# A change to a kernel

A Trainium2 kernel in Tile for eight cores. Each change is traced through the code before it is run; then its result is given, and at the end why.

## The inputs

From the reference program:

~~~python
kernel_name = 'mk_flamingo_gated_d1_seqx_r8_868bf6'
~~~

The reference program's inputs, by name, type and shape, before any split over the cores:

~~~text
x: bfloat16 [4, 256, 256]
ctx_512: bfloat16 [4, 256, 64]
g_xattn: bfloat16 [1]
g_ffn: bfloat16 [1]
L0_xattn_W_k: bfloat16 [64, 64]
L0_xattn_b_k: bfloat16 [64]
L0_xattn_ln_gamma: bfloat16 [256]
L0_xattn_ln_beta: bfloat16 [256]
L0_ffn_router_w: bfloat16 [256, 8]
L0_ffn_w1: bfloat16 [8, 256, 1024]
L0_ffn_w2: bfloat16 [8, 512, 256]
L0_ffn_w_gate: bfloat16 [256, 1024]
L0_ffn_w_up: bfloat16 [256, 1024]
L0_ffn_w_down: bfloat16 [1024, 256]
~~~

## The kernel

This version passes the check below.

~~~python
import concourse.bass as bass
import concourse.tile as tile
from concourse import mybir
from concourse.libnrt import PhysicalAddress, get_dma_mask_from_physical, logical_to_physical_core_id
BF = mybir.dt.bfloat16
F32 = mybir.dt.float32
I32 = mybir.dt.int32
ACT = mybir.ActivationFunctionType
ALU = mybir.AluOpType
AX = mybir.AxisListType
ENG = mybir.EngineType
C = 96
def input_shard_spec():
    batch = ("core_a", "core_b")
    return {
        "x": (batch, None, None),
        "ctx_512": (batch, None, None),
        "L0_ffn_w1": ("hbm", None, None),
        "L0_ffn_w2": ("hbm", None, None),
        "L0_ffn_w_gate": (None, "hbm"),
        "L0_ffn_w_up": (None, "hbm"),
        "L0_ffn_w_down": ("hbm", None),
    }
def kernel(tc, ins, outs):
    nc = tc.nc
    out = outs[0]
    with (
        tc.sbuf_pool(name="cst", bufs=1) as cst,
        tc.sbuf_pool(name="wk", bufs=2) as wk,
        tc.psum_pool(name="ps", bufs=1) as ps,
        tc.manual_schedule(engines={ENG.Activation, ENG.DVE, ENG.PE, ENG.Pool}),
    ):
        V, S, PE, GP = nc.vector, nc.scalar, nc.tensor, nc.gpsimd
        def sbt(name, shape, dt=F32):
            return cst.tile(shape, dt, name=name)
        def pst(tag, shape, dt=F32, bufs=2):
            return ps.tile(shape, dt, tag=tag, name="p" + tag, bufs=bufs)
        ctx_sb = sbt("ctx_sb", [128, 2, 65], BF)
        x_sb = sbt("x_sb", [128, 2, 256], BF)
        wa = sbt("wa", [64, 65], BF)
        gam = sbt("gam", [128, 256], BF)
        bet = sbt("bet", [128, 256], BF)
        rw = sbt("rw", [128, 2, 8], BF)
        gx = sbt("gx", [128, 1], BF)
        gf = sbt("gf", [128, 1], BF)
        wg = sbt("wg", [128, 2, 512], BF)
        wu = sbt("wu", [128, 2, 512], BF)
        wd = sbt("wd", [128, 4, 256], BF)
        w1 = [sbt(f"w1_{e}", [128, 2, 1024], BF) for e in range(4)]
        w2 = [sbt(f"w2_{e}", [128, 4, 256], BF) for e in range(4)]
        nc.sync.dma_start(out=ctx_sb[:, :, 0:64], in_=ins["ctx_512"][0].rearrange("(t p) d -> p t d", p=128))
        nc.sync.dma_start(out=x_sb[:], in_=ins["x"][0].rearrange("(t p) d -> p t d", p=128))
        nc.sync.dma_start(out=wa[:, 0:64], in_=ins["L0_xattn_W_k"][:, :])
        nc.sync.dma_start(out=gam[:], in_=ins["L0_xattn_ln_gamma"][:].unsqueeze(0).to_broadcast([128, 256]))
        nc.sync.dma_start(out=gx[:], in_=ins["g_xattn"][:].unsqueeze(0).to_broadcast([128, 1]))
        nc.sync.dma_start(out=bet[:], in_=ins["L0_xattn_ln_beta"][:].unsqueeze(0).to_broadcast([128, 256]))
        nc.sync.dma_start(out=gf[:], in_=ins["g_ffn"][:].unsqueeze(0).to_broadcast([128, 1]))
        nc.sync.dma_start(out=wg[:], in_=ins["L0_ffn_w_gate"].rearrange("(k p) f -> p k f", p=128))
        nc.sync.dma_start(out=wu[:], in_=ins["L0_ffn_w_up"].rearrange("(k p) f -> p k f", p=128))
        for e in range(4):
            nc.sync.dma_start(out=w1[e][:], in_=ins["L0_ffn_w1"][e].rearrange("(k p) f -> p k f", p=128))
            nc.sync.dma_start(out=w2[e][:], in_=ins["L0_ffn_w2"][e].rearrange("(k p) f -> p k f", p=128))
            if e == 0:
                nc.sync.dma_start(out=wd[:], in_=ins["L0_ffn_w_down"].rearrange("(k p) f -> p k f", p=128))
        cm = sbt("cm", [128, 2, 256], BF)
        idb = sbt("idb", [128, 128], BF)
        idh = sbt("idh", [128, 128], BF)
        tri = sbt("tri", [128, 128], BF)
        ones = sbt("ones", [128, 512], BF)
        one = ones[:, 0:128]
        iot = sbt("iot", [128, C], BF)
        e5 = sbt("e5", [128, 1])
        S.preload_act_table_set("natural_log_exp_and_others")
        V.memset(idb[:], 0.0)
        V.memset(cm[:, 0, 128:256], -1.0 / 256)
        V.memset(cm[:, 1, 0:128], -1.0 / 256)
        GP.affine_select(out=idb[:], in_=idb[:], pattern=[[-1, 128]], base=0, channel_multiplier=1, compare_op=ALU.not_equal, fill=1.0)
        for k in range(2):
            V.tensor_scalar(cm[:, k, k * 128:k * 128 + 128], idb[:], -1.0 / 256, None, ALU.add)
        V.memset(ones[:], 1.0)
        V.memset(e5[:], 1e-5)
        V.tensor_scalar(idh[:], idb[:], 0.5, None, ALU.mult)
        V.memset(ctx_sb[:, :, 64:65], 1.0)
        GP.dma_start(out=wa[:, 64:65], in_=ins["L0_xattn_b_k"][:].unsqueeze(1))
        par = GP.partition_id() % 2
        GP.dma_start(out=rw[:, :, 0:4], in_=ins["L0_ffn_router_w"][:, bass.ds(par * 4, 4)].rearrange("(k p) e -> p k e", p=128))
        GP.dma_start(out=rw[:, :, 4:8], in_=ins["L0_ffn_router_w"][:, bass.ds(4 - par * 4, 4)].rearrange("(k p) e -> p k e", p=128))
        GP.affine_select(out=tri[:], in_=one, pattern=[[1, 128]], base=0, channel_multiplier=-1, compare_op=ALU.is_gt, fill=0.0)
        GP.iota(iot[:], pattern=[[1, C]], base=0, channel_multiplier=0, allow_small_or_imprecise_dtypes=True)
        def pair(name, w, dt=F32):
            return sbt(name, [128, 2, w], dt)
        s6, mv, cx, nm1, xc = pair("s6", 6), pair("mv", 2), pair("cx", 1), pair("nm1", 1), pair("xc", 256)
        sq, v, lv, q = pair("sq", 256, BF), pair("v", 1), pair("lv", 1), pair("q", 1)
        L, nm, ex, sm = pair("L", 256), pair("nm", 1), pair("ex", 256, BF), pair("sm", 1)
        rs, rt, x1c, lx = pair("rs", 1), pair("rt", 1), pair("x1c", 256, BF), pair("lx", 8)
        hn = [sbt(f"hn{t}", [128, 256], BF) for t in range(2)]
        v2, lv2, r2 = pair("v2", 1), pair("lv2", 1), pair("r2", 1)
        drt, dr2, eT = pair("drt", 128, BF), pair("dr2", 128, BF), [sbt(f"eT{t}", [128, 2, 128], BF) for t in range(2)]
        l, m8, mk, mb, pm = pair("l", 8), pair("m8", 8), pair("mk", 4, BF), pair("mb", 4), pair("pm", 4, BF)
        av, dl, th, mh, g2 = pair("av", 1), pair("dl", 4), pair("th", 4), pair("mh", 4), pair("g2", 4, BF)
        hT = sbt("hT", [128, 2, 256], BF)
        xT = sbt("xT", [128, 2, 256], BF)
        cT = sbt("cT", [65, 256], BF)
        cc_sb = sbt("cc_sb", [128, 2, 65], BF)
        G = sbt("G", [65, 65], BF)
        M1 = sbt("M1", [65, 256], BF)
        Mg = sbt("Mg", [65, 256], BF)
        uT = [sbt(f"uT{t}", [65, 128], BF) for t in range(2)]
        cs = sbt("cs", [128, 8])
        eg, eg1, er, tgx, tgf = (sbt(n, [128, 1]) for n in ("eg", "eg1", "er", "tgx", "tgf"))
        ci = sbt("ci", [1, 1], I32)
        cf = sbt("cf", [1, 1])
        part = [sbt(f"part{t}", [128, 256], BF) for t in range(2)]
        every = sbt("every", [128, 8, 512], BF)
        o_sb = sbt("o_sb", [128, 4, 512], BF)
        plg = pst("lg", [128, 64], bufs=1)
        op = ps.tile([128, 2, 256], F32, name="op")
        def warm(n, w=512):
            for _ in range(n):
                PE.matmul(dmy[:, 0:w], lhsT=one, rhs=ones[:, 0:w], start=True, stop=True, skip_group_check=True)
        pcc = pst("u", [128, 2, 65])
        for j in range(2):
            for k in range(2):
                PE.matmul(pcc[:, j, :], lhsT=cm[:, k, j * 128:j * 128 + 128], rhs=ctx_sb[:, k, :], start=(k == 0), stop=(k == 1))
        S.copy(cc_sb[:], pcc[:])
        pcT = pst("g", [65, 256])
        for k in range(2):
            PE.matmul(pcT[:], lhsT=ctx_sb[:, k, :], rhs=cm[:, k, :], start=(k == 0), stop=(k == 1))
        V.bn_stats(s6[:, 0, :], x_sb[:, 0, :])
        V.tensor_copy(cT[:], pcT[:])
        px = [pst("s", [128, 2, 128], BF) for t in range(2)]
        for k in range(2):
            PE.transpose(px[0][:, k, :], x_sb[:, 0, k * 128:k * 128 + 128], idb[:])
        S.copy(xT[:, :, 0:128], px[0][:])
        pG = pst("g", [65, 65])
        PE.matmul(pG[:], lhsT=wa[:], rhs=wa[:], start=True, stop=True)
        V.tensor_copy(G[:], pG[:])
        for k in range(2):
            PE.transpose(px[1][:, k, :], x_sb[:, 1, k * 128:k * 128 + 128], idb[:])
        V.tensor_copy(xT[:, :, 128:256], px[1][:])
        pM = pst("g", [65, 256])
        PE.matmul(pM[:], lhsT=G[:], rhs=cT[:], start=True, stop=True)
        S.copy(M1[:], pM[:])
        V.bn_stats(s6[:, 1, :], x_sb[:, 1, :])
        for t in range(2):
            p = pst("u", [65, 128])
            for k in range(2):
                PE.matmul(p[:], lhsT=cc_sb[:, k, :], rhs=xT[:, k, t * 128:t * 128 + 128], start=(k == 0), stop=(k == 1))
            V.tensor_copy(uT[t][:], p[:])
        V.tensor_tensor(Mg[:], pM[:], gam[0:65, :], ALU.mult)
        S.activation(eg[:], gx[:], ACT.Exp, scale=2.0)
        sM = [pst("s", [128, 256]) for t in range(2)]
        for t in range(2):
            PE.matmul(sM[t][:], lhsT=uT[t][:], rhs=M1[:], start=True, stop=True)
        sG = pst("g", [128, 2, 256])
        for t in range(2):
            PE.matmul(sG[:, t, :], lhsT=uT[t][:], rhs=Mg[:], start=True, stop=True)
        dmy = pst("u", [128, 512])
        for t in range(2):
            V.bn_aggr(mv[:, t, :], s6[:, t, :])
        V.tensor_scalar(cx[:], mv[:, :, 1:2], 1e-5, 256e-6, ALU.add, ALU.mult)
        V.tensor_scalar(eg1[:], eg[:], 1.0, None, ALU.add)
        V.reciprocal(er[:], eg1[:])
        V.tensor_scalar(tgx[:], er[:], -2.0, 1.0, ALU.mult, ALU.add)
        V.scalar_tensor_tensor(nm1[:], tgx[:].unsqueeze(1).to_broadcast([128, 2, 1]), -1.0 / 256, mv[:, :, 0:1], ALU.mult, ALU.subtract)
        for t in range(2):
            GP.tensor_scalar(xc[:, t, :], x_sb[:, t, :], nm1[:, t, :], 1.0, ALU.add, ALU.mult)
        for t in range(2):
            S.activation(sq[:, t, :], sM[t][:], ACT.Square, accum_out=v[:, t, :])
            S.activation(lv[:, t, :], v[:, t, :], ACT.Ln, scale=1.0 / 256, bias=cx[:, t, :])
            S.activation(q[:, t, :], lv[:, t, :], ACT.Exp, scale=-0.5)
        for t in range(2):
            PE.matmul(op[:, t, :], lhsT=idh[:], rhs=x_sb[:, t, :], start=(t == 0), stop=False, skip_group_check=True)
        warm(3)
        for k in range(2):
            PE.matmul(plg[:, 0:8], lhsT=one, rhs=rw[:, k, :], start=(k == 0), stop=(k == 1))
        for t in range(2):
            for k in range(2):
                PE.matmul(plg[:, 8 + 8 * t:16 + 8 * t], lhsT=xT[:, k, t * 128:t * 128 + 128], rhs=rw[:, k, :], start=(k == 0), stop=(k == 1))
        for t in range(2):
            V.scalar_tensor_tensor(L[:, t, :], sG[:, t, :], q[:, t, :], bet[:], ALU.mult, ALU.add)
            V.tensor_reduce(nm[:, t, :], L[:, t, :], axis=AX.X, op=ALU.max, negate=True)
            S.activation(ex[:, t, :], L[:, t, :], ACT.Exp, bias=nm[:, t, :], accum_out=sm[:, t, :])
        warm(1, 256)
        peT = [pst("g", [128, 2, 128], BF) for t in range(2)]
        for t in range(2):
            for k in range(2):
                PE.transpose(peT[t][:, k, :], ex[:, t, k * 128:k * 128 + 128], idb[:])
            warm(1)
        V.reciprocal(rs[:, 0, :], sm[:, 0, :])
        V.tensor_copy(cs[:], plg[:, 0:8])
        V.tensor_tensor(rt[:, 0, :], tgx[:], rs[:, 0, :], ALU.mult)
        V.scalar_tensor_tensor(lx[:, 0, :], cs[:], nm1[:, 0, :], plg[:, 8:16], ALU.mult, ALU.add)
        V.scalar_tensor_tensor(x1c[:, 0, :], ex[:, 0, :], rt[:, 0, :], xc[:, 0, :], ALU.mult, ALU.add)
        S.copy(eT[0][:], peT[0][:])
        V.reciprocal(rs[:, 1, :], sm[:, 1, :])
        V.scalar_tensor_tensor(lx[:, 1, :], cs[:], nm1[:, 1, :], plg[:, 16:24], ALU.mult, ALU.add)
        V.tensor_tensor(rt[:, 1, :], tgx[:], rs[:, 1, :], ALU.mult)
        V.tensor_copy(eT[1][:], peT[1][:])
        V.scalar_tensor_tensor(x1c[:, 1, :], ex[:, 1, :], rt[:, 1, :], xc[:, 1, :], ALU.mult, ALU.add)
        for t in range(2):
            GP.tensor_scalar(drt[:, t, :], idh[:], 0.0, rt[:, t, :], ALU.add, ALU.mult)
        for t in range(2):
            S.activation(sq[:, t, :], x1c[:, t, :], ACT.Square, accum_out=v2[:, t, :])
            S.activation(lv2[:, t, :], v2[:, t, :], ACT.Ln, scale=1.0 / 256, bias=e5[:])
            S.activation(r2[:, t, :], lv2[:, t, :], ACT.Exp, scale=-0.5)
        for t in range(2):
            GP.tensor_scalar(hn[t][:], x1c[:, t, :], 0.0, r2[:, t, :], ALU.add, ALU.mult)
        for t in range(2):
            for k in range(2):
                PE.matmul(plg[:, 24 + 8 * t:32 + 8 * t], lhsT=eT[t][:, k, :], rhs=rw[:, k, :], start=(k == 0), stop=(k == 1))
        for t in range(2):
            V.scalar_tensor_tensor(l[:, t, :], plg[:, 24 + 8 * t:32 + 8 * t], rt[:, t, :], lx[:, t, :], ALU.mult, ALU.add)
        V.tensor_scalar(dr2[:, 0, :], idb[:], r2[:, 0, :], None, ALU.mult)
        for t in range(2):
            V.max(m8[:, t, :], l[:, t, :])
            PE.matmul(op[:, t, :], lhsT=drt[:, t, :], rhs=ex[:, t, :], start=False, stop=False, skip_group_check=True)
        V.tensor_tensor(mk[:], l[:, :, 0:4], m8[:, :, 1:2].to_broadcast([128, 2, 4]), ALU.is_ge)
        V.tensor_scalar(mb[:], mk[:], -512.0, 512.0, ALU.mult, ALU.add)
        warm(1)
        def h_T(t):
            ph = pst("g", [128, 2, 128])
            for k in range(2):
                PE.matmul(ph[:, k, :], lhsT=x1c[:, t, k * 128:k * 128 + 128], rhs=dr2[:, t, :], start=True, stop=True)
            (S.copy if t == 0 else V.tensor_copy)(hT[:, :, t * 128:t * 128 + 128], ph[:])
        h_T(0)
        warm(1)
        S.preload_act_table_set("silu_and_others")
        pos = plg[:, 40:48].rearrange("p (t e) -> p t e", t=2)
        cnt = plg[:, 48:52]
        PE.matmul(pos[:, 0, :], lhsT=tri[:], rhs=mk[:, 0, :], start=True, stop=True)
        PE.matmul(pos[:, 1, :], lhsT=one, rhs=mk[:, 0, :], start=True, stop=False)
        PE.matmul(pos[:, 1, :], lhsT=tri[:], rhs=mk[:, 1, :], start=False, stop=True)
        V.tensor_tensor(pm[:], mb[:], pos, ALU.add)
        V.tensor_scalar(dr2[:, 1, :], idb[:], r2[:, 1, :], None, ALU.mult)
        sel = [sbt(f"sel{t}", [128, 4, C], BF) for t in range(2)]
        selg = [sbt(f"selg{t}", [128, 4, C], BF) for t in range(2)]
        hs = sbt("hs", [128, 2, 4 * C], BF)
        st = [sbt(f"st{t}", [C, 4, 128], BF) for t in range(2)]
        bc = [128, 4, C]
        def select(eng, t, io):
            return eng.tensor_tensor(sel[t][:], io[:].unsqueeze(1).to_broadcast(bc), pm[:, t, :].unsqueeze(2).to_broadcast(bc), ALU.is_equal)
        def weigh(eng, t):
            return eng.tensor_tensor(selg[t][:], sel[t][:], g2[:, t, :].unsqueeze(2).to_broadcast(bc), ALU.mult)
        h_T(1)
        select(V, 0, iot)
        select(V, 1, iot)
        PE.matmul(cnt, lhsT=one, rhs=mk[:, 0, :], start=True, stop=False)
        PE.matmul(cnt, lhsT=one, rhs=mk[:, 1, :], start=False, stop=True)
        def shared_up(c):
            pg = pst("g", [128, 2, 256])
            pu = pst("u", [128, 2, 256])
            for (pp, w) in ((pg, wg), (pu, wu)):
                for f in range(2):
                    cc = (c * 2 + f) * 128
                    for k in range(2):
                        PE.matmul(pp[:, f, :], lhsT=w[:, k, cc:cc + 128], rhs=hT[:, k, :], start=(k == 0), stop=(k == 1))
            sg = wk.tile([128, 2, 256], BF, name="sg")
            S.activation(sg[:], pg[:], ACT.Silu)
            return sg, pu
        def shared_mul(sg, pu):
            ac = wk.tile([128, 2, 256], BF, name="ac")
            V.scalar_tensor_tensor(ac[:], sg[:], tgf[:], pu[:], ALU.mult, ALU.mult)
            return ac
        def shared_down(c, ac, fs_=(0, 1)):
            for f in fs_:
                for t in range(2):
                    PE.matmul(op[:, t, :], lhsT=ac[:, f, t * 128:t * 128 + 128], rhs=wd[:, c * 2 + f, :], start=False, stop=False, skip_group_check=True)
        acs = []
        def expert_up(e, hs, pre=None):
            pg = pst("g", [128, 4, C])
            pu = pst("u", [128, 4, C])
            for (pp, o) in ((pg, 0), (pu, 512)):
                for f in range(4):
                    for k in range(2):
                        PE.matmul(pp[:, f, :], lhsT=w1[e][:, k, o + f * 128:o + f * 128 + 128], rhs=hs[:, k, e * C:e * C + C], start=(k == 0), stop=(k == 1))
            sg = wk.tile([128, 4, C], BF, name="esg")
            S.activation(sg[:], pg[:], ACT.Silu)
            if pre:
                acs.append(pre())
            ac = wk.tile([128, 4, C], BF, name="eac")
            V.tensor_tensor(ac[:], sg[:], pu[:], ALU.mult)
            return ac
        def expert_down(e, ac):
            p = pst("s", [C, 256])
            for f in range(4):
                PE.matmul(p[:], lhsT=ac[:, f, :], rhs=w2[e][:, f, :], start=(f == 0), stop=(f == 3))
            y = wk.tile([C, 256], BF, name="y")
            (S.copy if e % 2 == 1 else V.tensor_copy)(y[:], p[:])
            return y
        def scatter(e, y):
            for t in range(2):
                PE.matmul(op[:, t, :], lhsT=st[t][:, e, :], rhs=y[:], start=False, stop=(e == 3), skip_group_check=True)
        sg0, pu0 = shared_up(0)
        S.activation(tgf[:], gf[:], ACT.Tanh)
        V.tensor_reduce(cf[:], cnt[0:1, :], axis=AX.X, op=ALU.max)
        V.tensor_tensor(av[:], m8[:, :, 0:1], m8[:, :, 1:2], ALU.add)
        V.scalar_tensor_tensor(dl[:], av[:].to_broadcast([128, 2, 4]), -0.5, l[:, :, 0:4], ALU.mult, ALU.add)
        V.tensor_copy(ci[:], cf[:])
        for t in range(2):
            S.activation(th[:, t, :], dl[:, t, :], ACT.Tanh, scale=r2[:, t, :])
        pgt = [pst("s", [128, 4 * C]) for k in range(2)]
        for k in range(2):
            for t in range(2):
                PE.matmul(pgt[k][:], lhsT=hn[t][:, k * 128:k * 128 + 128], rhs=sel[t][:].rearrange("p e c -> p (e c)"), start=(t == 0), stop=(t == 1))
        V.tensor_scalar(mh[:], mk[:], 0.5, tgf[:], ALU.mult, ALU.mult)
        V.scalar_tensor_tensor(g2[:], th[:], 1.0, mh[:], ALU.add, ALU.mult)
        for t in range(2):
            weigh(GP, t)
        S.copy(hs[:, 0, :], pgt[0][:])
        V.tensor_copy(hs[:, 1, :], pgt[1][:])
        ac0 = shared_mul(sg0, pu0)
        sg1, pu1 = shared_up(1)
        a = [None] * 4
        y = [None] * 4
        a[0] = expert_up(0, hs, pre=lambda: shared_mul(sg1, pu1))
        ac1 = acs[0]
        shared_down(0, ac0)
        a[1] = expert_up(1, hs)
        y[0] = expert_down(0, a[0])
        pst_ = pst("s", [C, 8, 128], BF)
        for t in range(2):
            for e in range(4):
                PE.transpose(pst_[:, 4 * t + e, :], selg[t][:, e, :], idb[:])
        S.copy(st[0][:], pst_[:, 0:4, :])
        V.tensor_copy(st[1][:], pst_[:, 4:8, :])
        a[2] = expert_up(2, hs)
        y[1] = expert_down(1, a[1])
        scatter(0, y[0])
        a[3] = expert_up(3, hs)
        y[2] = expert_down(2, a[2])
        scatter(1, y[1])
        shared_down(1, ac1, (0,))
        y[3] = expert_down(3, a[3])
        shared_down(1, ac1, (1,))
        scatter(2, y[2])
        scatter(3, y[3])
        most = nc.values_load(ci[:], engines=(ENG.PE, ENG.Activation, ENG.DVE), min_val=0, max_val=256)
        fb = tc.alloc_semaphore("overflow")
        fg, fu, fs = pst("g", [128, 512]), pst("u", [128, 512]), pst("s", [128, 512])
        fsb = fs[:].bitcast(BF)
        io, hr = sbt("io", [128, C], BF), sbt("hr", [128, 2, 4 * C], BF)
        fsg, fac, fy = sbt("fsg", [128, 4, C], BF), sbt("fac", [128, 4, C], BF), sbt("fy", [C, 256], BF)
        with tc.If(most > C, preferred_fallthrough_block=False):
            finished = {}
            with tc.tile_critical(name="overflow", done=finished):
                n = 0
                def step(eng, *fns):
                    nonlocal n
                    eng.wait_ge(fb, n)
                    for f in fns:
                        i = f()
                    i.then_inc(fb, 1)
                    n += 1
                for r in range(1, -(-256 // C)):
                    step(V, lambda: V.tensor_scalar(io[:], iot[:], float(r * C), None, ALU.add))
                    step(V, *[lambda t=t: select(V, t, io) for t in range(2)])
                    step(V, *[lambda t=t: weigh(V, t) for t in range(2)])
                    for k in range(2):
                        step(PE, *[lambda t=t: PE.matmul(fs[:, 0:4 * C], lhsT=hn[t][:, k * 128:k * 128 + 128], rhs=sel[t][:].rearrange("p e c -> p (e c)"), start=(t == 0), stop=(t == 1)) for t in range(2)])
                        step(V, lambda: V.tensor_copy(hr[:, k, :], fs[:, 0:4 * C]))
                    for t in range(2):
                        step(PE, *[lambda e=e: PE.transpose(fsb[0:C, e * 128:e * 128 + 128], selg[t][:, e, :], idb[:]) for e in range(4)])
                        step(V, lambda: V.tensor_copy(st[t][:].rearrange("p e c -> p (e c)"), fsb[0:C, 0:512]))
                    for e in range(4):
                        step(PE, *[lambda pp=pp, o=o, f=f, k=k: PE.matmul(pp[:, f * C:f * C + C], lhsT=w1[e][:, k, o + f * 128:o + f * 128 + 128], rhs=hr[:, k, e * C:e * C + C], start=(k == 0), stop=(k == 1)) for (pp, o) in ((fg, 0), (fu, 512)) for f in range(4) for k in range(2)])
                        step(S, lambda: S.activation(fsg[:].rearrange("p f c -> p (f c)"), fg[:, 0:4 * C], ACT.Silu))
                        step(V, lambda: V.tensor_tensor(fac[:].rearrange("p f c -> p (f c)"), fsg[:].rearrange("p f c -> p (f c)"), fu[:, 0:4 * C], ALU.mult))
                        step(PE, *[lambda f=f: PE.matmul(fs[0:C, 0:256], lhsT=fac[:, f, :], rhs=w2[e][:, f, :], start=(f == 0), stop=(f == 3)) for f in range(4)])
                        step(V, lambda: V.tensor_copy(fy[:], fs[0:C, 0:256]))
                        step(PE, *[lambda t=t: PE.matmul(op[:, t, :], lhsT=st[t][:, e, :], rhs=fy[:], start=False, stop=False, skip_group_check=True) for t in range(2)])
                finished[(fb, n)] = [io, hr, fsg, fac, fy, fg, fu, fs, op, *sel, *selg, *st, iot, pm, g2, *hn, idb, *w1, *w2]
        S.copy(part[0][:], op[:, 0, :])
        S.copy(part[1][:], op[:, 1, :])
        with tc.collective(replica_groups=[list(range(8))], shared_outs=[every[:]], sems=4) as cc:
            for arm in tc.SwitchCoreId([ENG.Pool, ENG.DVE, ENG.SP], n=256):
                base = arm.logical - arm.logical % 8
                r = arm.logical % 8
                dst = logical_to_physical_core_id(base, arm.node_id_4)
                def lane(q, t):
                    return cc.sems[0 if q == 1 else 1 if q < 4 else 2 + t]
                if r != 0:
                    pa = PhysicalAddress.from_phys(dst, node_id=arm.node_id_4)
                    for t in range(2):
                        cc.remote_dma(every[:, r, t * 256:t * 256 + 256], part[t][:], remote_sem=lane(r, t), pid=pa.pnc, routing_id=arm.pa.rid,
                                      dma_engine_mask=get_dma_mask_from_physical(int(arm) % 128, dst))
                else:
                    def total(qs, n):
                        return n * sum(bin(get_dma_mask_from_physical(logical_to_physical_core_id(base + q, arm.node_id_4), dst)).count("1") for q in qs)
                    cc.wait_entry_barrier(synchronizes=[every[:]])
                    cc.wait_inc(cc.sems[0], total([1], 2), acquire=[every[:, 1, :]])
                    for t in range(2):
                        V.tensor_tensor(o_sb[:, 0, t * 256:t * 256 + 256], part[t][:], every[:, 1, t * 256:t * 256 + 256], ALU.add)
                    nc.sync.dma_start(out=out[0].rearrange("(t p) d -> p t d", p=128), in_=o_sb[:, 0, :].rearrange("p (t d) -> p t d", t=2))
                    cc.wait_inc(cc.sems[1], total([2, 3], 2), acquire=[every[:, 2:4, :]])
                    V.tensor_tensor(o_sb[:, 1, :], every[:, 2, :], every[:, 3, :], ALU.add)
                    nc.sync.dma_start(out=out[1].rearrange("(t p) d -> p t d", p=128), in_=o_sb[:, 1, :].rearrange("p (t d) -> p t d", t=2))
                    for t in range(2):
                        c0, c1 = t * 256, t * 256 + 256
                        cc.wait_inc(cc.sems[2 + t], total([4, 5, 6, 7], 1), acquire=[every[:, 4:8, c0:c1]])
                        V.tensor_tensor(o_sb[:, 2:4, c0:c1], every[:, 4:8:2, c0:c1], every[:, 5:8:2, c0:c1], ALU.add)
                        nc.sync.dma_start(out=out[2:4, t * 128:t * 128 + 128, :].rearrange("b p d -> p b d"), in_=o_sb[:, 2:4, c0:c1])
~~~

## The check

Each version is built for the chip and then run in the instruction-level simulator with its race detector on. The run must end, and the outputs must be finite and agree with the reference within bounds. A version can fail by a data race, a semaphore race, a deadlock, NaN or inf, wrong values, a read of memory that it has not written, or a refusal by the build. The simulator fills memory that was never written with NaN and refuses most reads of bytes that still belong to an earlier tile. Tile gives a tile its slot at its first write; tiles of one tag take their slots in the order in which the code first writes them, while other ready work may be reordered; a deadlock over slots is found when the kernel is built. The race detector takes semaphore waits and drains, with what follows from them, as order. Queue order serves between TensorE's matmuls and transposes, except in the row-tile case below; on another engine it does not order a compute instruction's write after an earlier compute instruction's read, whatever the distance. It also counts as data races, when nothing orders them, two engines on one PSUM bank and 32-partition quadrant, reads included; two matmuls from different row tiles of one tiling mode into one bank and quadrant; and two Pool instructions in which different Q7 cores both read or both write the same 16 partitions, the cores being counted from each operand's start partition. A wait on an engine's compute instruction covers its earlier compute instructions. Most reads of SBUF or PSUM bytes last written under another tensor's name are refused, padding included.

## Change 1, to the kernel above

~~~diff
--- before.py
+++ after.py
@@ -111,8 +111,8 @@
         ci = sbt("ci", [1, 1], I32)
         cf = sbt("cf", [1, 1])
         part = [sbt(f"part{t}", [128, 256], BF) for t in range(2)]
-        every = sbt("every", [128, 8, 512], BF)
-        o_sb = sbt("o_sb", [128, 4, 512], BF)
+        every = sbt("every", [128, 4, 512], BF)
+        o_sb = sbt("o_sb", [128, 1, 512], BF)
         plg = pst("lg", [128, 64], bufs=1)
         op = ps.tile([128, 2, 256], F32, name="op")
         def warm(n, w=512):
@@ -372,31 +372,43 @@
                 finished[(fb, n)] = [io, hr, fsg, fac, fy, fg, fu, fs, op, *sel, *selg, *st, iot, pm, g2, *hn, idb, *w1, *w2]
         S.copy(part[0][:], op[:, 0, :])
         S.copy(part[1][:], op[:, 1, :])
-        with tc.collective(replica_groups=[list(range(8))], shared_outs=[every[:]], sems=4) as cc:
+        with tc.collective(replica_groups=[list(range(8))], shared_outs=[every[:]], shared_ins=[p[:] for p in part], sems=4) as cc:
             for arm in tc.SwitchCoreId([ENG.Pool, ENG.DVE, ENG.SP], n=256):
+                me = int(arm) % 128
                 base = arm.logical - arm.logical % 8
                 r = arm.logical % 8
-                dst = logical_to_physical_core_id(base, arm.node_id_4)
-                def lane(q, t):
-                    return cc.sems[0 if q == 1 else 1 if q < 4 else 2 + t]
-                if r != 0:
-                    pa = PhysicalAddress.from_phys(dst, node_id=arm.node_id_4)
-                    for t in range(2):
-                        cc.remote_dma(every[:, r, t * 256:t * 256 + 256], part[t][:], remote_sem=lane(r, t), pid=pa.pnc, routing_id=arm.pa.rid,
-                                      dma_engine_mask=get_dma_mask_from_physical(int(arm) % 128, dst))
+                def core(q):
+                    return logical_to_physical_core_id(base + q, arm.node_id_4)
+                def pnc(q):
+                    return PhysicalAddress.from_phys(core(q), node_id=arm.node_id_4).pnc
+                def engines(q, to):
+                    return bin(get_dma_mask_from_physical(core(q), core(to))).count("1")
+                if r == 0:
+                    cc.wait_entry_barrier(synchronizes=[every[:]])
+                    for t in range(2):
+                        c0, c1 = t * 256, t * 256 + 256
+                        cc.wait_inc(cc.sems[t], engines(1, 0) + engines(2, 0), acquire=[every[:, 0:2, c0:c1]])
+                        V.tensor_tensor(o_sb[:, 0, c0:c1], part[t][:], every[:, 0, c0:c1], ALU.add)
+                    nc.sync.dma_start(out=out[0].rearrange("(t p) d -> p t d", p=128), in_=o_sb[:, 0, :].rearrange("p (t d) -> p t d", t=2))
+                    nc.sync.dma_start(out=out[1].rearrange("(t p) d -> p t d", p=128), in_=every[:, 1, :].rearrange("p (t d) -> p t d", t=2))
+                    for t in range(2):
+                        c0, c1 = t * 256, t * 256 + 256
+                        cc.wait_inc(cc.sems[2 + t], engines(4, 0) + engines(6, 0), acquire=[every[:, 2:4, c0:c1]])
+                        nc.sync.dma_start(out=out[2:4, t * 128:t * 128 + 128, :].rearrange("b p d -> p b d"), in_=every[:, 2:4, c0:c1])
+                elif r == 1:
+                    for t in range(2):
+                        cc.remote_dma(every[:, 0, t * 256:t * 256 + 256], part[t][:], remote_sem=cc.sems[t], pid=pnc(0), routing_id=arm.pa.rid,
+                                      dma_engine_mask=get_dma_mask_from_physical(me, core(0)))
+                elif r % 2:
+                    for t in range(2):
+                        cc.remote_sem_update(cc.sems[t], pid=pnc(r - 1), routing_id=arm.pa.rid, release_for_reading=[part[t][:]],
+                                             dma_engine_mask=get_dma_mask_from_physical(me, core(r - 1)))
+                    for t in range(2):
+                        cc.wait_inc(cc.sems[2 + t], engines(r - 1, 0), acquire_for_writing=[part[t][:]], block_collective=True)
                 else:
-                    def total(qs, n):
-                        return n * sum(bin(get_dma_mask_from_physical(logical_to_physical_core_id(base + q, arm.node_id_4), dst)).count("1") for q in qs)
-                    cc.wait_entry_barrier(synchronizes=[every[:]])
-                    cc.wait_inc(cc.sems[0], total([1], 2), acquire=[every[:, 1, :]])
-                    for t in range(2):
-                        V.tensor_tensor(o_sb[:, 0, t * 256:t * 256 + 256], part[t][:], every[:, 1, t * 256:t * 256 + 256], ALU.add)
-                    nc.sync.dma_start(out=out[0].rearrange("(t p) d -> p t d", p=128), in_=o_sb[:, 0, :].rearrange("p (t d) -> p t d", t=2))
-                    cc.wait_inc(cc.sems[1], total([2, 3], 2), acquire=[every[:, 2:4, :]])
-                    V.tensor_tensor(o_sb[:, 1, :], every[:, 2, :], every[:, 3, :], ALU.add)
-                    nc.sync.dma_start(out=out[1].rearrange("(t p) d -> p t d", p=128), in_=o_sb[:, 1, :].rearrange("p (t d) -> p t d", t=2))
-                    for t in range(2):
-                        c0, c1 = t * 256, t * 256 + 256
-                        cc.wait_inc(cc.sems[2 + t], total([4, 5, 6, 7], 1), acquire=[every[:, 4:8, c0:c1]])
-                        V.tensor_tensor(o_sb[:, 2:4, c0:c1], every[:, 4:8:2, c0:c1], every[:, 5:8:2, c0:c1], ALU.add)
-                        nc.sync.dma_start(out=out[2:4, t * 128:t * 128 + 128, :].rearrange("b p d -> p b d"), in_=o_sb[:, 2:4, c0:c1])
+                    for t in range(2):
+                        cc.wait_inc(cc.sems[t], engines(r + 1, r), acquire=[part[t][:]], block_collective=True)
+                        cc.remote_dma_fused([bass.RemoteDMATransfer(
+                            srcs=[bass.Src(part[t][:]), bass.Src(part[t][:], pnc=pnc(r + 1), read_sem=cc.sems[2 + t].sem)],
+                            dsts=[bass.Dst(every[:, r // 2, t * 256:t * 256 + 256], rid=arm.pa.rid, pnc=pnc(0), write_sem=cc.sems[(0 if r == 2 else 2) + t].sem)],
+                            dma_engine_mask=get_dma_mask_from_physical(me, core(0)), alu_op=bass.HOSTGEN_ALU_ADD)])
~~~

### Trace

1. The diff, hunk by hunk.
- `every` goes from `[128, 8, 512]` to `[128, 4, 512]` and `o_sb` from `[128, 4, 512]` to `[128, 1, 512]`, both BF.
- The collective gains `shared_ins` over `part[0]` and `part[1]` and keeps `sems=4`.
- The helpers `lane` and `total` go; `me`, `core`, `pnc` and `engines` come.
- Core 0 has one pair of V adds instead of three groups, and its SP stores of batches 1, 2 and 3 now read `every` directly.
- Core 1 sends both halves to slot 0. Cores 3, 5 and 7 only signal their left neighbour and then wait. Cores 2, 4 and 6 wait, then issue a two-source DMA with an add into core 0. No PSUM bank or pool tag changes.

2. Space and indices. `every` falls from 8192 to 4096 bytes per partition and `o_sb` from 4096 to 1024, so SBUF use shrinks. `o_sb[:, 0, ...]` is the only index left on that tile. Slot indices into `every` are 0, `r // 2` for r = 2, 4, 6, which gives 1, 2, 3, and the reads `0:2`, `1` and `2:4`. None exceeds 3.

3. Which slots are filled, and with what? Originally batch 0 was core 0 + core 1, batch 1 was 2 + 3, batch 2 was 4 + 5, batch 3 was 6 + 7. Now core 1 writes slot 0, added to core 0's `part`. Core 2 writes slot 1 from its `part[t]` and that of `pnc(r + 1)`, core 3. Core 4 fills slot 2 with 4 + 5, and core 6 fills slot 3 with 6 + 7. The stores send `every[:, 1, :]` to `out[1]` and `every[:, 2:4, c0:c1]` to `out[2:4, t * 128:...]`. Half t is columns t*256 to t*256+255, and the token row is t*128 + p, so both views carry 128 x 2 x 256. Values match.

4. Does the add in the DMA change precision? Both sources are BF tiles and the destination is BF, as with the removed V adds from BF inputs to BF `o_sb`. The SDMA engines have an inline elementwise add of two streams (the Trainium skill, "DMA: Bandwidth & Descriptors"), with a limit of 2048 elements on trn2; a row here holds 256. That page ties per-element accumulate to the software generator, but it concerns a destination read-modify-write. Here two sources go to a fresh destination through `HOSTGEN_ALU_ADD`, a different form. The lost-update warning does not apply, since nothing reads the destination bytes beforehand.

5. Semaphores on core 0. `cc.sems[0]` receives `engines(1, 0)` from core 1's t = 0 send, and core 2's `write_sem=cc.sems[(0 if r == 2 else 2) + t]`, t = 0, which uses the mask `get_dma_mask_from_physical(me, core(0))`, so `engines(2, 0)`. The wait asks for their sum. `sems[1]` is the same for t = 1. `sems[2]` gets core 4 and core 6 at t = 0, and the wait is `engines(4, 0) + engines(6, 0)`; `sems[3]` likewise. Could a partial set of increments meet a wait? Each wait asks for everything ever sent to that semaphore, so no subset reaches it. Each half has its own semaphore, so the DMAs of the two halves do not fill each other's count.

6. Semaphores on the pair, with r = 2 and 3. Core 3 sends `sems[0]` and `sems[1]` to core 2 with mask (core 3, core 2); core 2 waits `engines(r + 1, r)` = `engines(3, 2)`. Equal. Core 2's DMA then raises `read_sem` `sems[2 + t]` on core 3 over the mask (core 2, core 0); core 3 waits `engines(r - 1, 0)` = `engines(2, 0)`. Equal if the read semaphore counts once per engine, as the write one does. The last pair, 6 and 7, gives `engines(7, 6)` and `engines(6, 0)`. Core 2's incoming semaphores are 0 and 1, core 3's are 2 and 3, and nobody else targets them.

7. Can these waits form a cycle? Core 3 issues both updates before its first wait. Core 2's t = 0 wait needs only core 3's first update, after which it issues its DMA; t = 1 follows. Core 0 waits for cores 1, 2, 4 and 6, none of which waits for anything core 0 does after its entry. On core 0 the semaphore pairs 0/1 are taken before 2/3, and no sender depends on that order. No cycle appears.

8. Is `part` on the odd core written before the neighbour reads it? `S.copy(part[t][:], op[:, t, :])` is the writer, and `release_for_reading=[part[t][:]]` attaches the signal to those bytes. Core 2 waits with `acquire=[part[t][:]]` before the DMA, and its own `part[t]` is ordered by Tile from its own copy. `acquire_for_writing` holds core 3 until the read is over. `shared_ins` names the same tiles, which is needed for a remote address.

9. Core 0's stores now run on SP over bytes that a remote DMA wrote. `out[1]` reads both halves of slot 1; the two waits acquired `every[:, 0:2, 0:256]` and `every[:, 0:2, 256:512]`, so all of it is covered. Slots 2 and 3 are acquired per half just before each store. SP is in the `SwitchCoreId` engine list. The V adds read `part[t]` and slot 0, and their output is read by the first SP store, a tracked dependency.

10. May a sender write before the receiver is ready? Core 0 still calls `wait_entry_barrier(synchronizes=[every[:]])`. Cores 2 to 7 call none, though they receive semaphore increments; the old senders called none either but received no increments in these semaphores. How `remote_sem_update` and `remote_dma_fused` handle the entry handshake is not in the printed lines, and the Trainium skill does not say. This remains the open point, along with the omitted routing argument on the remote `Src`, whose default is not printed.

11. Weighing. Counts, slots, shapes and values agree, memory shrinks and no wait cycle exists. The riskiest new access is the even core's read of its neighbour's `part[t]`, whose start is closed by `release_for_reading=[part[t][:]]` with the `acquire=[part[t][:]]` wait. Residual risk is a builder refusal of the fused form or an unordered increment at entry. The forecast is a pass.

Verdict before the run: it passes the check (chance of passing: 71 in 100).

### Result

The version passed the check.

## Why change 1 passed

A near version failed with a data race:

~~~text
concourse.bass_interp.WorkerRaceCondition: Worker process crashed during simulation: 4 (exit code 1), 6 (exit code 1), 8 (exit code 1)
Worker 4 raised bass_rust.RaceCondition: The program ends on core 3 while core 2's remote DMA may still be reading part0_222 there: the source has no read_sem, and no engine of core 3 is ordered after the read. Give the source a read_sem and wait for it on core 3, or have core 3 wait for a signal or handshake that core 2 issues after its wait on the transfer's local_sem.
[cut]
~~~

From that version to this one:

~~~diff
--- before.py
+++ after.py
@@ -404,9 +404,11 @@
                         cc.remote_sem_update(cc.sems[t], pid=pnc(r - 1), routing_id=arm.pa.rid, release_for_reading=[part[t][:]],
                                              dma_engine_mask=get_dma_mask_from_physical(me, core(r - 1)))
+                    for t in range(2):
+                        cc.wait_inc(cc.sems[2 + t], engines(r - 1, 0), acquire_for_writing=[part[t][:]], block_collective=True)
                 else:
                     for t in range(2):
                         cc.wait_inc(cc.sems[t], engines(r + 1, r), acquire=[part[t][:]], block_collective=True)
                         cc.remote_dma_fused([bass.RemoteDMATransfer(
-                            srcs=[bass.Src(part[t][:]), bass.Src(part[t][:], pnc=pnc(r + 1))],
+                            srcs=[bass.Src(part[t][:]), bass.Src(part[t][:], pnc=pnc(r + 1), read_sem=cc.sems[2 + t].sem)],
                             dsts=[bass.Dst(every[:, r // 2, t * 256:t * 256 + 256], rid=arm.pa.rid, pnc=pnc(0), write_sem=cc.sems[(0 if r == 2 else 2) + t].sem)],
                             dma_engine_mask=get_dma_mask_from_physical(me, core(0)), alu_op=bass.HOSTGEN_ALU_ADD)])
~~~

The place most easily broken is the lifetime of `part[t]` on an odd core. Core 2's fused DMA reads core 3's `part[t]` remotely, so core 3 issues nothing that completes with that read. The near version had the source `bass.Src(part[t][:], pnc=pnc(r + 1))` and no wait on core 3; its run stopped with "the source has no read_sem, and no engine of core 3 is ordered after the read". The message names two cures, and this version takes the first: a `read_sem` that core 3 waits for.

This version adds both halves. `read_sem=cc.sems[2 + t].sem` makes core 2's read raise a semaphore on core 3, and `cc.wait_inc(cc.sems[2 + t], engines(r - 1, 0), acquire_for_writing=[part[t][:]], block_collective=True)` consumes it. The count agrees, because the DMA's mask is `get_dma_mask_from_physical(me, core(0))` with `me` on core r - 1. With `block_collective=True` the wait runs on Pool, and every announced count is waited for at the kernel's end, so core 3 cannot finish first.

The start of the read is closed by `release_for_reading=[part[t][:]]` on core 3 and by core 2's blocking `wait_inc` before the fused DMA. Core 0's waits ask for the full sum of both senders.

On a chip. No chip run of this version is shown, and a pass in the simulator leaves that open.

The trace in hindsight. The forecast was right. Step 8 decided it, with step 6's count: the read semaphore and the wait for it keep core 3 until the read is over, which is what the near version lacked. Step 7's "Core 2's t = 0 wait needs only core 3's first update" holds: the waits are on `sems[0]`, then `sems[1]`.

One sentence of step 8 is false: "`acquire_for_writing` holds core 3 until the read is over". That argument orders only core 3's later writes of `part[t]`, and there are none; the Pool wait from `block_collective=True` and the wait at the kernel's end are what hold core 3. Step 6 rested on a guess ("if the read semaphore counts once per engine"), and step 10 left the entry handshake and the routing of the remote `Src` to unseen lines; the pass settles these doubts for the simulator only. Step 4's "a different form" of add was likewise not shown by printed lines, and the build accepted it.

To carry over. When a core's DMA reads another core's buffer, check that the source core is told of the finished read and waits for it (with a `read_sem`, for a count equal to the engines in the reader's mask) before it ends or rewrites the buffer.
